# A change to a kernel

A Trainium2 kernel in raw Bass. Each change is traced through the code before it is run; then its result is given, and at the end why.

## The inputs

The reference program's inputs, by name, type and shape:

~~~text
L0_attn_x: float32 [1, 2048, 256]
L0_attn_q_a_w: float32 [682, 256]
L0_attn_q_a_ln: float32 [682]
L0_attn_q_b_w: float32 [2048, 682]
L0_attn_kv_a_w: float32 [96, 256]
L0_attn_kv_a_ln: float32 [32]
L0_attn_kv_b_w: float32 [3072, 32]
L0_attn_o_w: float32 [256, 2048]
L0_ffn_gate_w: float32 [256, 32]
L0_ffn_w_gate: float32 [32, 256, 176]
L0_ffn_w_up: float32 [32, 256, 176]
L0_ffn_w_down: float32 [32, 176, 256]
L0_ffn_sw_gate: float32 [256, 352]
L0_ffn_sw_up: float32 [256, 352]
L0_ffn_sw_down: float32 [352, 256]
L0_c: float32 [1, 256]
L0_wmod: float32 [256, 1536]
~~~

## The kernel

This version passes the check below. Parts that the changes do not touch are left out, as marked.

~~~python
from contextlib import ExitStack
import numpy as np
import concourse.bass as bass
from concourse import mybir
F32 = mybir.dt.float32
F32R = mybir.dt.float32r
F16 = mybir.dt.float16
I32 = mybir.dt.int32
U32 = mybir.dt.uint32
ALU = mybir.AluOpType
ACT = mybir.ActivationFunctionType
AX = mybir.AxisListType
ds = bass.ds
P = 128
S = 2048
D = 256
T = S // P
DK = D // P
H = 16
ROPE = 64
HALF = ROPE // 2
C = 32
QK = 128
V = 128
KA = ROPE + C
KR = C + 1
QR = 682
RT = -(-QR // P)
RL = QR - (RT - 1) * P
HC = H * C
QC = 512
E = 32
TOPK = 6
GROUPS = 4
EPG = E // GROUPS
M = 176
MH = M // 2
RW = D + 1 + TOPK
WIN = DK * 2 * M
WOUT = 2 * D
SLOT_TILES = S * TOPK // P + E
STEPS_V = 2 * 9
MX = T
SCALE = float(1.0 / np.sqrt(np.float32(QK)))
STEPS = 32
P_SCALE = 2.0 ** 14
C_SCALE = 16.0
# ... lines 48 to 53 stand in the diff
    def __call__(self, instruction):
        instruction.then_inc(self.semaphore, 1)
        self.now += 1
        self.engine.wait_ge(self.semaphore, self.before + self.now)
    def mark(self, instruction):
        instruction.then_inc(self.semaphore, 1)
        self.now += 1
    def settle(self):
        self.engine.wait_ge(self.semaphore, self.before + self.now)
    def enter(self, i, each):
        self.start, self.each = self.before + self.now, each
        self.before, self.now = self.start + i * each, 0
    def leave(self, end, unit=1):
        assert self.now == self.each * unit, (self.now, self.each, unit)
        self.before, self.now = self.start + end * self.each, 0
def program(nc, a, out):
    top = ExitStack()
    with top:
        def sb(stack, name, cols, dt=F32, parts=P):
            return stack.enter_context(nc.sbuf_tensor(name, [parts, cols], dt))
        x = sb(top, "x", T * D)
        ident = sb(top, "ident", P)
        ones = sb(top, "ones", P)
        mod = sb(top, "mod", 6 * D)
        wov = sb(top, "wov", 4 * D)
        cbar = sb(top, "cbar", T * HC)
        sizes = {"gate": DK * E, "lower": P, "limits": E * T, "numbers": 1, "tokens": T, "own": SLOT_TILES, "regions": E}
        routing = [sb(top, name, cols) for name, cols in sizes.items()]
        slots_dram = nc.dram_tensor("expert_rows", [E * S + 4 * P, RW], F32, kind="Internal").ap()
        ranked_dram = nc.dram_tensor("ranked_out", [SLOT_TILES * P + TOPK * S, D], F32, kind="Internal").ap()
        att = ExitStack()
        with att:
            hT = sb(att, "hT", DK * S)
            weff = sb(att, "weff", DK * H * KA)
            c_hi = sb(att, "c_hi", T * CP, F16)
            c_lo = sb(att, "c_lo", T * CP, F16)
            cosq = sb(att, "cosq", 2 * QC)
            sinq = sb(att, "sinq", 2 * QC)
            keys = [sb(att, name, S, F32R) for name in ("kr_hi", "kr_lo", "kc_pair", "kc_one")]
            mods_and_weights(nc, a, x, ident, ones, mod, wov, hT, weff, c_hi, c_lo, cosq, sinq, keys, cbar)
            attention(nc, hT, weff, c_hi, c_lo, cosq, sinq, keys, ident, a, routing, slots_dram, cbar)
        ffn(nc, a, x, ident, mod, wov, cbar, routing, slots_dram, ranked_dram, out)
def mods_and_weights(nc, a, x, ident, ones, mod, wov, hT, weff, c_hi, c_lo, cosq, sinq, keys, cbar):
    st = ExitStack()
    with st:
        def sb(name, cols, dt=F32):
            return st.enter_context(nc.sbuf_tensor(name, [P, cols], dt))
        def pb(name, banks=1):
            return st.enter_context(nc.psum_tensor(name, [P, 512 * banks], F32))
        def sem(name):
            return st.enter_context(nc.semaphore(name))
        ccol = sb("ccol", 3 * DK)
        cwide = sb("cwide", DK * P)
        gate_sign = sb("gate_sign", D)
        wqaT = sb("wqaT", DK * QR)
        caug = wqaT[:, 0:T * CP]
        wqa = sb("wqa", RT * D)
        lnq = sb("lnq", RT)
        wkvT = sb("wkvT", DK * KA)
        lnkv = sb("lnkv", C)
        fold = sb("fold", H * KA)
        wv = cbar[:, H * D:H * D + H * C]
        woT = cbar[:, 0:H * D]
        wqb = sb("wqb", 2 * QR)
        afold = sb("afold", RT * H * KA)
        wmod = afold[:, 0:DK * 6 * D]
        hbuf = sb("hbuf", 2 * D)
        hTb = sb("hTb", 2 * D)
        stats = sb("stats", T * 6)
        mv = sb("mv", T * 2)
# ... lines 124 to 179 left out
        def _(sp):
# ... lines 181 to 200 left out
            sp.dma_start(fold[ROPE:P, :].rearrange("p (h n) -> p h n", h=H)[:, :, ROPE:KA],
                         a["wk"].rearrange("p (h n) -> p h n", h=H)).then_inc(fold_ready, 16)
            with sp.Fori(0, H // 2) as trip_no:
# ... lines 204 to 209 left out
        def _(gp):
# ... lines 211 to 218 left out
            step(gp.tensor_copy(fold[0:ROPE, :].rearrange("p (h n) -> p h n", h=H)[:, :, 0:ROPE],
                                ident[0:ROPE, 0:ROPE].rearrange("p (h n) -> p h n", h=1).to_broadcast([ROPE, H, ROPE])))
            gp.sem_inc(consts, 4)
            for q in range(T // 4):
                base, rest = q % 2 * ROPE, (1 - q % 2) * ROPE
                cols = slice(q * QC, (q + 1) * QC)
                turned, kept = slice(base, base + ROPE), slice(rest, rest + C)
                gp.wait_ge(kraw_ready, q + 1)
                for part in (turned, slice(rest, rest + ROPE)):
                    gp.tensor_copy(kr_hi[part, cols], kraw[turned, :]).then_inc(hi_ready, 1)
# ... lines 229 to 232 left out
                for part in (turned, slice(rest, rest + ROPE)):
                    step(gp.tensor_tensor(kr_lo[part, cols], kraw[turned, :], kr_hi[turned, cols].bitcast(F32), ALU.subtract))
# ... lines 235 to 239 left out
        def _(act):
# ... lines 241 to 270 left out
            with act.Fori(0, H // 2) as trip_no:
                h = trip_no * 2
                for u in range(2):
                    act.wait_ge(a_mm, h + u + 3)
                    for r in range(RT):
                        n = P if r < RT - 1 else RL
                        src = pw[u][0:n, (r // 3) * 512 + (r % 3) * KA:(r // 3) * 512 + (r % 3 + 1) * KA]
                        last = act.activation(afold[0:n, ds((h + u) * KA + r * H * KA, KA)], src, ACT.Copy,
                                              scale=lnq[0:n, r:r + 1])
                    last.then_inc(a_used, 1)
            for c in range(3):
                for k in range(DK):
                    n = c * DK + k
                    act.wait_ge(w_mm, n + 1)
                    act.copy(weff[:, k * H * KA + c * 512:k * H * KA + (c + 1) * 512],
                             pw[n % 2][:, 0:512]).then_inc(w_used, 1)
        @block.vector
        def _(v):
# ... lines 289 to 310 left out
            for part in (1, 4):
                step(v.tensor_scalar(mod[:, part * D:(part + 1) * D], mod[:, part * D:(part + 1) * D], 1.0, None,
                                     ALU.add))
            for part in (2, 5):
                g = mod[:, part * D:(part + 1) * D]
# ... lines 316 to 356 left out
            for q in range(T // 4):
                base, rest = q % 2 * ROPE, (1 - q % 2) * ROPE
                tok = slice(q // 2 * QC, (q // 2 + 1) * QC)
                turned = slice(base, base + ROPE)
                for j in range(4):
# ... lines 362 to 366 left out
                    at_rope, at_rest = base, rest
# ... lines 368 to 379 left out
                v.tensor_copy(kraw[rest:rest + C, :], pk[0][rest:rest + C, :]).then_inc(k_used, 1)
# ... lines 381 to 407 left out
        def _(pe):
# ... lines 409 to 421 left out
            def turn(n, u):
                pe.wait_ge(h_ready, n + 1)
                for k in range(DK):
                    last = pe.transpose(pt[u][:, k * P:(k + 1) * P], hbuf[:, u * D + k * P:u * D + (k + 1) * P],
                                        ident[:, :])
                last.then_inc(ht_mm, 1)
# ... lines 428 to 439 left out
            turn(0, 0)
            with pe.Fori(0, T // 2 - 1) as trip_no:
                t = trip_no * 2
                for u in range(2):
                    turn(t + u + 1, 1 - u)
                    latents(t + u, u)
            turn(T - 1, 1)
# ... lines 447 to 465 left out
                        last = pe.matmul(pw[u][0:n, (r // 3) * 512 + (r % 3) * KA:(r // 3) * 512 + (r % 3 + 1) * KA],
                                         wqb[:, u * QR + r * P:u * QR + r * P + n],
                                         fold[:, h * KA:(h + 1) * KA], start=(r % 3 == 0), stop=True,
                                         skip_group_check=True)
                    last.then_inc(a_mm, 1)
            pe.wait_ge(a_used, H + 2)
            for n in range(3 * DK):
                c, k = n // DK, n % DK
                if n < T // 4:
                    pe.wait_ge(diag_ready, n + 1)
                    if n >= 2:
                        pe.wait_ge(rq_used, n - 1)
                    pe.matmul(pt[n % 2][:, :], ones[:, :], (rot_a, rot_b)[n % 2][:, :], start=True,
                              stop=True).then_inc(rq_mm, 1)
                if n >= 2:
                    pe.wait_ge(w_used, n - 1)
                for r in range(RT):
                    m = P if r < RT - 1 else RL
                    last = pe.matmul(pw[n % 2][:, 0:512], wqa[0:m, r * D + k * P:r * D + (k + 1) * P],
                                     afold[0:m, r * H * KA + c * 512:r * H * KA + (c + 1) * 512],
                                     start=(r == 0), stop=(r == RT - 1))
                last.then_inc(w_mm, 1)
            pe.wait_ge(k_used, T // 4 + 1)
            for g in range(4):
                if g >= 2:
                    pe.wait_ge(ov_used, g - 1)
                for j in range(4):
                    h = 4 * g + j
                    last = pe.matmul(pk[g % 2][C * j:C * (j + 1), 0:D], wv[:, h * C:(h + 1) * C],
                                     woT[:, h * D:(h + 1) * D], start=True, stop=True)
                last.then_inc(ov_mm, 1)
def attention(nc, hT, weff, c_hi, c_lo, cosq, sinq, keys, ident, a, routing, slots_dram, cbar):
    st = ExitStack()
    with st:
        def sb(name, cols, dt=F32):
            return st.enter_context(nc.sbuf_tensor(name, [P, cols], dt))
        def pb(name, cols=QC):
            return st.enter_context(nc.psum_tensor(name, [P, cols], F32))
        def sem(name):
            return st.enter_context(nc.semaphore(name))
        kr_hi, kr_lo, kc_pair, kc_one = keys
        qr_hi, qr_lo, qc_hi, qc_lo = ([sb(f"{name}{u}", QC, F32R) for u in range(2)]
                                      for name in ("qr_hi", "qr_lo", "qc_hi", "qc_lo"))
        wq = sb("wq", DK * P)
        prob = [sb(f"prob{n}", 2 * QC) for n in range(2)]
        prob_hi = [sb(f"prob_hi{n}", 2 * QC, F16) for n in range(NB)]
        prob_lo = [sb(f"prob_lo{n}", 2 * QC, F16) for n in range(NB)]
        prob_scale = sb("prob_scale", 1)
        identr = sb("identr", P, F32R)
        qr_raw = sb("qr_raw", QC)
        rot = sb("rot", QC)
        maxes = sb("maxes", 2 * MX)
        maxneg = sb("maxneg", 4 * KR, F32R)
        att_t = sb("att_t", QC)
        recip = sb("recip", 8)
        zeros = sb("zeros", 4 * RW)
        p_s = [pb("p_s0", 2 * QC), pb("p_s1", 2 * QC)]
        ring = [pb(f"ring{n}") for n in range(RING)]
        p_o = pb("p_o")
        wq_ready = sem("wq_ready")
        ring_mm = sem("ring_mm")
        ring_used = sem("ring_used")
        q_ready = sem("q_ready")
        neg_ready = sem("neg_ready")
        s_mm = sem("s_mm")
        p_ready = sem("p_ready")
        lo_ready = sem("lo_ready")
        o_mm = sem("o_mm")
        o_copied = sem("o_copied")
        zero_rows = sem("zero_rows")
        zeroed = sem("zeroed")
# ... lines 537 to 551 stand in the diff
                    places = MAX_AT[g][c][done[c] - BEGUN[g][c]:] if more else ()
                    if open_max[c]:
                        now.append(("max", c, done[c], 1))
                        open_max[c], done[c] = False, done[c] + 1
                    elif places and places[0] == at[c]:
# ... lines 557 to 570 stand in the diff
        @block.sync
        def _(sp):
            rows = slots_dram.rearrange("(n p r) d -> n p (r d)", p=P, r=4)
            sp.wait_ge(zero_rows, 3)
            with sp.Fori(0, E * S // (4 * P) + 1) as n:
                sp.dma_start(rows[ds(n, 1), :, :].rearrange("a p n -> (a p) n"), zeros[:, :]).then_inc(zeroed, 16)
            gate, lower, limits, numbers, tokens, own, regions = routing
            for k in range(DK):
                sp.dma_start(gate[:, k * E:(k + 1) * E], a["gate"][k * P:(k + 1) * P, :]).then_inc(zeroed, 16)
            for name, tensor in (("lower", lower), ("limits", limits), ("numbers", numbers), ("tokens", tokens), ("own", own),
                                 ("regions", regions)):
                sp.dma_start(tensor[:, :], a[name]).then_inc(zeroed, 16)
            sp.wait_ge(zeroed, 16 * (E * S // (4 * P) + 1 + DK + 6))
        @block.gpsimd
        def _(gp):
            gp.memset(prob_scale[:, :], float(np.log(P_SCALE))).then_inc(zero_rows, 1)
            gp.wait_ge(zero_rows, 1)
            gp.memset(maxneg[:, :].bitcast(F32), 0.0).then_inc(zero_rows, 1)
            gp.wait_ge(zero_rows, 2)
            gp.memset(zeros[:, :], 0.0).then_inc(zero_rows, 1)
            with gp.Fori(0, H) as h:
                for s in range(STEPS):
                    n = h * STEPS + s
                    gp.wait_ge(p_ready, n + 3)
                    gp.wait_ge(o_mm, n + 1)
                    gp.tensor_tensor(prob_lo[s % NB][:, :], prob[s % 2][:, :], prob_hi[s % NB][:, :],
                                     ALU.subtract).then_inc(lo_ready, 1)
        @block.scalar
        def _(act):
            w3 = weff[:, :].rearrange("p (k n) -> p k n", k=DK)
            def copy_wq(h):
                wide = wq[:, :].rearrange("p (k n) -> p k n", k=DK)
                act.copy(wide[:, :, 0:ROPE], w3[:, :, ds(h * KA, ROPE)]).then_inc(wq_ready, 1)
                for n in range(2):
                    act.copy(wide[:, :, ROPE + n * C:ROPE + (n + 1) * C],
                             w3[:, :, ds(h * KA + ROPE, C)]).then_inc(wq_ready, 1)
            def head(h, more=True):
                for s in range(STEPS):
                    n = h * STEPS + s
                    act.wait_ge(s_mm, n + 1)
                    act.wait_ge(lo_ready, n + 1)
                    act.wait_ge(o_mm, n + 1)
                    act.activation(prob[s % 2][:, :], p_s[s % 2][:, :], ACT.Exp, bias=prob_scale[:, :],
                                   scale=SCALE)
                    act.activation(prob_hi[s % NB][:, :], p_s[s % 2][:, :], ACT.Exp, bias=prob_scale[:, :],
                                   scale=SCALE).then_inc(p_ready, 1)
                    if s == 3 and more:
                        act.wait_ge(ring_mm, use_of(2 * h, "turn") + 1)
                        copy_wq(h + 1)
            act.preload_act_table(ACT.Exp)
            copy_wq(0)
            with act.Fori(0, H - 1) as h:
                head(h)
            head(H - 1, more=False)
        @block.vector
        def _(v):
            step = Chain(v, vec)
            def project_rope(half, use, bank):
                tok = slice(half * QC, (half + 1) * QC)
                v.wait_ge(ring_mm, use + 1)
                step.mark(v.tensor_tensor(qr_raw[:, :], bank[:, :], cosq[:, tok], ALU.mult))
                for n, (dst, src) in enumerate(((HALF, 0), (0, HALF), (ROPE + HALF, ROPE), (ROPE, ROPE + HALF))):
                    turned = v.tensor_tensor(rot[dst:dst + HALF, :], bank[src:src + HALF, :], sinq[src:src + HALF, tok], ALU.mult)
                    if n < 3:
                        step.mark(turned)
                turned.then_inc(ring_used, 1)
                v.wait_ge(ring_used, use + 1 + RING)
                step.settle()
                step(v.tensor_tensor(qr_raw[:, :], qr_raw[:, :], rot[:, :], ALU.add))
            def split(m, half, use, bank, first=False):
                if not first:
                    v.wait_ge(s_mm, 16 * m - 16)
                step.mark(v.tensor_copy(qr_hi[half][:, :], qr_raw[:, :]))
                v.wait_ge(ring_mm, use + 1)
                v.tensor_copy(qc_hi[half][:, :], bank[:, :]).then_inc(q_ready, 1)
                step.settle()
                step(v.tensor_tensor(qr_lo[half][:, :], qr_raw[:, :], qr_hi[half][:, :].bitcast(F32), ALU.subtract))
                v.wait_ge(q_ready, 2 * m + 1)
                v.tensor_tensor(qc_lo[half][:, :], bank[:, :], qc_hi[half][:, :].bitcast(F32), ALU.subtract).then_inc(ring_used, 1)
                v.wait_ge(ring_used, use + 1 + RING)
                v.sem_inc(q_ready, 1)
            by_tile = maxes[:, :].rearrange("p (j c k) -> p j c k", j=4, c=2)
            def maximum(c, n, m, use, bank, last):
                at = 8 * (n // 4) + 4 * c + n % 4
                v.wait_ge(ring_mm, use + 1)
                v.tensor_reduce(maxes[:, at:at + 1], bank[:, :], AX.X, ALU.max).then_inc(ring_used, 1)
                if last:
                    v.wait_ge(ring_used, use + 1 + RING)
                    v.tensor_reduce(maxneg[:, :].rearrange("p (j z) -> p j z", j=4)[:, :, 0:KR:C], by_tile, AX.X, ALU.max,
                                    negate=True).then_inc(neg_ready, 1)
                    v.wait_ge(neg_ready, m + 1)
            def rows(m, half, use, bank):
                v.wait_ge(ring_mm, use + 1)
                v.wait_ge(q_ready, 2 * m + 2)
                step.mark(v.tensor_copy(qc_lo[half][C:C + 1, :], bank[0:1, :]))
                v.tensor_copy(qc_lo[half][ROPE + C:ROPE + C + 1, :], bank[C:C + 1, :]).then_inc(ring_used, 1)
            def copy_out(m):
                v.wait_ge(o_mm, 16 * m + 16 + NB)
                v.tensor_copy(att_t[:, :], p_o[:, :]).then_inc(o_copied, 1)
            def turn(half, h, use, bank):
                v.wait_ge(ring_mm, use + 1)
                src = bank[:, :].rearrange("p (b s n) -> p b s n", b=4, s=2)
                r = recip[:, :].rearrange("p (b s n) -> p b s n", b=4, s=2)
                step(v.reciprocal(r, src[:, :, :, C:C + 1]))
                dst = cbar[:, half * 8 * HC:(half + 1) * 8 * HC].rearrange("p (s b n) -> p b s n", s=2, b=4)
                v.tensor_tensor(dst[:, :, :, ds(h * C, C)], src[:, :, :, 0:C], r.to_broadcast([P, 4, 2, C]),
                                ALU.mult).then_inc(ring_used, 1)
# ... lines 678 to 687 stand in the diff
                                maximum(c, n, m + 1, use_of(m, (c, n)), ring[PLACE[c, n] % RING], (c, n) == MAXIMA[-1])
# ... lines 689 to 699 stand in the diff
            for i, (c, n) in enumerate(MAXIMA):
                maximum(c, n, 0, 2 + i, ring[(2 + i) % RING], i == len(MAXIMA) - 1)
            rows(0, 0, USES - 2, ring[(USES - 2) % RING])
            project_rope(1, USES - 1, ring[(USES - 1) % RING])
            split(1, 1, USES, ring[USES % RING], first=True)
            half_head(0, 0, first=True)
            half_head(0, 1)
            start = step.now
            with v.Fori(1, H - 1) as h:
                step.before, step.now = start + (h - 1) * STEPS_V, 0
                half_head(h, 0)
                half_head(h, 1)
                assert step.now == STEPS_V, step.now
            step.before, step.now = start + (H - 2) * STEPS_V, 0
            half_head(H - 1, 0, after=False)
            half_head(H - 1, 1, more=False, after=False)
            copy_out(2 * H - 1)
            turn(1, H - 1, use_of(2 * H - 1, "turn", 1), ring[-1 % RING])
        @block.tensor
        def _(pe):
            for s, n in ((ring_used, RING), (p_ready, 2), (lo_ready, 2), (o_mm, NB), (o_copied, 1)):
                pe.sem_inc(s, n)
            def project(side, half, use, bank):
                pe.wait_ge(ring_used, use + 1)
                for k in range(DK):
                    for c in range(2):
                        last = pe.matmul(bank[c * ROPE:(c + 1) * ROPE, :], wq[:, k * P + side * ROPE:k * P + (side + 1) * ROPE],
                                         hT[:, k * S + (2 * half + c) * QC:k * S + (2 * half + c + 1) * QC],
                                         start=(k == 0), stop=(k == DK - 1))
                last.then_inc(ring_mm, 1)
            def project_rope(h, half, use, bank):
                pe.wait_ge(wq_ready, 3 * h + 3)
                project(0, half, use, bank)
            def project_rest(half, use, bank):
                project(1, half, use, bank)
            def maximum(c, n, part, m, half, use, bank):
                j, kc = n // 4, n % 4
                kk, qq = ((kr_hi, qr_hi), (kc_pair, qc_hi))[part]
                if part == 0:
                    if n == 0:
                        pe.wait_ge(q_ready, 2 * m + 1)
                    pe.wait_ge(ring_used, use + 1)
                b = slice(c * ROPE, (c + 1) * ROPE)
                last = pe.matmul(bank[:, :], qq[half][b, j * P:(j + 1) * P], kk[b, kc * QC:(kc + 1) * QC],
                                 start=(part == 0), stop=(part == 1))
                if part == 1:
                    last.then_inc(ring_mm, 1)
            def rows(m, use, bank):
                pe.wait_ge(neg_ready, m + 1)
                pe.wait_ge(ring_used, use + 1)
                for j in range(4):
                    last = pe.matmul(bank[0:KR, j * P:(j + 1) * P], maxneg[:, j * KR:(j + 1) * KR], identr[:, :],
                                     start=True, stop=True)
                last.then_inc(ring_mm, 1)
            def turn(m, use, bank):
                pe.wait_ge(o_copied, m + 2)
                pe.wait_ge(ring_used, use + 1)
                for b in range(4):
                    last = pe.transpose(bank[:, b * P:(b + 1) * P], att_t[:, b * P:(b + 1) * P], ident[:, :])
                last.then_inc(ring_mm, 1)
            issued = {}
            def score(c, kt, part, m, half, rows_use):
                issued[part] = issued.get(part, 0) + 1
                first_of_two = issued[part] % 2 == 1
                if part == 0 and first_of_two:
                    if kt == 0:
                        pe.wait_ge(q_ready, 2 * m + 2)
                    pe.wait_ge(p_ready, 16 * m + kt + 1)
                if part == len(PARTS) - 1 and first_of_two and kt == 0:
                    pe.wait_ge(ring_used, rows_use + 1 + RING)
                kk, qq, n = PARTS[part]
                b = slice(c * ROPE, c * ROPE + n)
                done = pe.matmul(p_s[kt % 2][:, c * QC:(c + 1) * QC], kk[b, kt * P:(kt + 1) * P], qq[half][b, :],
                                 start=(part == 0), stop=(part == len(PARTS) - 1))
                if part == len(PARTS) - 1 and not first_of_two:
                    done.then_inc(s_mm, 1)
            def weigh(kt, m):
                pe.wait_ge(lo_ready, 16 * m + kt + 3)
                if kt == 0:
                    pe.wait_ge(o_copied, m + 1)
                for part, (cc, pp) in enumerate(((c_hi, prob_hi[kt % NB]), (c_lo, prob_hi[kt % NB]),
                                                 (c_hi, prob_lo[kt % NB]))):
                    for j in range(2):
                        last = pe.matmul(p_o[j * CP:(j + 1) * CP, :], cc[:, kt * CP:(kt + 1) * CP],
                                         pp[:, j * QC:(j + 1) * QC], start=(kt == 0 and part == 0),
                                         stop=(kt == 15 and part == 2))
# ... lines 786 to 810 stand in the diff
            project_rest(0, 1, ring[1])
            for i in range(0, len(MAXIMA), 2):
                for part in range(2):
                    for k in range(2):
                        c, n = MAXIMA[i + k]
                        maximum(c, n, part, 0, 0, 2 + i + k, ring[(2 + i + k) % RING])
            rows(0, USES - 2, ring[(USES - 2) % RING])
            for kt in range(2):
                for part in range(len(PARTS)):
                    for c in range(2):
                        score(c, kt, part, 0, 0, USES - 2)
            project_rope(0, 1, USES - 1, ring[(USES - 1) % RING])
            project_rest(1, USES, ring[USES % RING])
            half_head(0, 0, first=True)
            half_head(0, 1)
            with nc.Fori(1, H - 1, engines=[pe.engine], hint_back_edge=True) as h:
                half_head(h, 0)
                half_head(h, 1)
            half_head(H - 1, 0, after=False)
            half_head(H - 1, 1, more=False, after=False)
            turn(2 * H - 1, use_of(2 * H - 1, "turn", 1), ring[-1 % RING])
def ffn(nc, a, x, ident, mod, wov, cbar, routing, slots_dram, ranked_dram, out):
    outer = ExitStack()
    with outer:
        weight = outer.enter_context(nc.sbuf_tensor("weight", [P, T * 8], F32))
        mixture(nc, a, x, ident, mod, wov, cbar, routing, weight, slots_dram, ranked_dram)
        combine(nc, x, weight, ranked_dram, out)
def mixture(nc, a, x, ident, mod, wov, cbar, routing, weight, slots_dram, ranked_dram):
    st = ExitStack()
    with st:
        def sb(name, cols, dt=F32, parts=P):
            return st.enter_context(nc.sbuf_tensor(name, [parts, cols], dt))
        def pb(name):
            return st.enter_context(nc.psum_tensor(name, [P, 512], F32))
        def sem(name):
            return st.enter_context(nc.semaphore(name))
        U = 8
        UNITS = 2 * T
        PADG = 16
        PADE = E + 8
        GROUP = ((0, 2), (2, 8), (8, 16))
        gate, lower, limits, numbers, tokens, own, regions = routing
        ones = sb("ones2", P)
        chosen_before = [regions] + [sb(f"chosen_before{n}", E) for n in range(len(GROUP))]
        ws = [sb("ws0", WIN + WOUT), sb("ws1", WIN + WOUT)]
        ctb = [sb("ctb0", HC), sb("ctb1", HC)]
        stats = sb("stats2", T * 6)
        mv = sb("mv2", T * 2)
        rstd = sb("rstd2", T)
        mcol = sb("mcol", 2 * DK)
        hall = sb("hall", T * RW)
        h2T = sb("h2T", T * D)
        sc = sb("sc", T * E)
        tmp = sb("tmp", T * E)
        chosen = sb("chosen", T * E)
        val = sb("val", T * E)
        vtop = sb("vtop", T * 8)
        slot = sb("slot", T * 8, U32)
        gpad = sb("gpad", T * PADG)
        gtop = sb("gtop", T * 8)
        gkey = sb("gkey", T * 8)
        grep = sb("grep", T * PADG)
        gmask = sb("gmask", T * GROUPS)
        gpen = sb("gpen", T * GROUPS)
        epad = sb("epad", T * PADE)
        etop = sb("etop", T * 8)
        ekey = sb("ekey", T * 8)
        erep = sb("erep", T * PADE)
        picked = sb("picked", E)
        ntiles = sb("ntiles", E)
        scan = [sb("scan0", E), sb("scan1", E)]
        texp = sb("texp", E)
        tcol = sb("tcol", 4)
        spread = sb("spread", 2 * P)
        own_slot = sb("own_slot", SLOT_TILES)
        tile_row = sb("tile_row", SLOT_TILES, I32, parts=1)
        tile_expert = sb("tile_expert", SLOT_TILES, I32, parts=1)
        wsum = sb("wsum", T)
        wn = sb("wn", T * E)
        pick = sb("pick", T * E)
        rows = [sb(f"rows{n}", RW) for n in range(U)]
        w = [sb(f"w{n}", WIN + WOUT) for n in range(U)]
        later = sb("later", TOPK)
        count = sb("count", 2)
        dest = [sb(f"dest{n}", 1, U32) for n in range(U)]
        rT = [sb("rT0", D), sb("rT1", D)]
        ex = [sb("ex0", M), sb("ex1", M)]
        hid = [sb("hid0", M), sb("hid1", M)]
        hidT = [sb("hidT0", 2 * P, parts=MH), sb("hidT1", 2 * P, parts=MH)]
        y = [sb(f"y{n}", D) for n in range(U)]
        bank = [pb(f"bank{n}") for n in range(8)]
        p_ct = p_g = bank[0:2]
        p_y = bank[2:4]
        p_t = p_h = bank[4:6]
# ... lines 905 to 958 left out
        def _(sp):
# ... lines 960 to 967 left out
            def load_rows(i, u, first=False):
# ... lines 969 to 971 left out
                sp.dma_start(rows[u][:, :], slots_dram[ds(r, P), :]).then_inc(row_ld[u], 16)
# ... lines 973 to 984 left out
        def _(gp):
# ... lines 986 to 1000 left out
            for g, (first, last) in enumerate(GROUP):
# ... lines 1002 to 1018 left out
        def _(act):
# ... lines 1020 to 1032 left out
            for t in range(T + 2):
# ... lines 1034 to 1041 left out
                for g, (first, last) in enumerate(GROUP):
# ... lines 1043 to 1092 left out
        def _(v):
# ... lines 1094 to 1167 left out
            def place(g):
# ... lines 1169 to 1179 left out
            def tile_table():
# ... lines 1181 to 1186 left out
                for i, d in enumerate((1, 2, 4, 8, 16)):
# ... lines 1188 to 1222 left out
            for t in range(T + 1):
# ... lines 1224 to 1227 left out
                for g in range(len(GROUP) - 1):
# ... lines 1229 to 1231 left out
                    if t == GROUP[g][1] + 2:
                        place(g)
# ... lines 1234 to 1240 left out
            for n in range(UNITS):
# ... lines 1242 to 1253 left out
                if n == 5:
                    place(END)
# ... lines 1256 to 1271 left out
            def address(i, u, again):
# ... lines 1273 to 1275 left out
                step(v.tensor_scalar(later[:, :], rows[u][:, D + 1:RW], own_slot[:, ds(i + u, 1)], None, ALU.is_gt))
                step(v.tensor_reduce(count[:, 0:1], later[:, :], AX.X, ALU.add))
                step(v.scalar_tensor_tensor(out=count[:, 1:2], in0=count[:, 0:1], scalar=float(S), in1=rows[u][:, D:D + 1],
# ... lines 1279 to 1292 left out
            start = step.now
            with v.Fori(1, SLOT_TILES // U - 1) as trip_no:
                step.before, step.now = start + (trip_no - 1) * 3 * U, 0
                routed_tiles(trip_no * U)
                assert step.now == 3 * U
            step.before, step.now = start + (SLOT_TILES // U - 2) * 3 * U, 0
            routed_tiles(SLOT_TILES - U, left=U)
        @block.tensor
        def _(pe):
# ... lines 1302 to 1359 left out
            for n, part in enumerate((4, 4, 3, 3)):
                c = part * D + n % 2 * P
# ... lines 1362 to 1419 left out
            def turn_rows(n, u, ring):
                pe.wait_ge(row_ld[u % U], ring)
                pe.wait_ge(r_used, n + 1)
                for k in range(DK):
                    last = pe.transpose(p_r[u % 2][:, k * P:(k + 1) * P], rows[u % U][:, k * P:(k + 1) * P], ident[:, :])
                last.then_inc(r_mm, 1)
            def gate_up(n, u, ring):
                pe.wait_ge(r_used, n + 3)
                pe.wait_ge(w_ld[u % U], ring)
# ... lines 1429 to 1446 left out
            def trip(i, u, ring, left=U):
                n = i + u
                turn_hidden(n, u)
                if left >= 3:
                    turn_rows(n + 3, u + 3, ring + (16 if u + 3 >= U else 0))
                if left >= 2:
                    gate_up(n + 2, u + 2, ring + (16 if u + 2 >= U else 0))
# ... lines 1454 to 1506 left out
def kernel(**inputs):
# ... lines 1508 to 1512 left out
    qb = given["L0_attn_q_b_w"].reshape(H, QK, QR)
# ... lines 1514 to 1516 left out
    kvb = given["L0_attn_kv_b_w"].reshape(H, QK - ROPE + V, C)
# ... lines 1518 to 1530 left out
    arrays = {
# ... lines 1532 to 1537 left out
        "wqb": qb.transpose(1, 0, 2).reshape(P, H * QR),
        "wkvT": kva.T,
        "lnkv": np.broadcast_to(given["L0_attn_kv_a_ln"], (P, C)),
        "wk": kvb[:, :QK - ROPE].transpose(1, 0, 2).reshape(QK - ROPE, H * C),
        "wv": kvb[:, QK - ROPE:].transpose(1, 0, 2).reshape(V, H * C),
        "woT": given["L0_attn_o_w"].T.reshape(H, V, D).transpose(1, 0, 2).reshape(V, H * D),
# ... lines 1544 to 1564 left out
~~~

## The check

Each version is built for the chip and then run in the instruction-level simulator with its race detector on. The run must end, and the outputs must be finite and agree with the reference within bounds. A version can fail by a data race, a semaphore race, a deadlock, NaN or inf, wrong values, a read of memory that it has not written, or a refusal by the build. The simulator fills memory that was never written with NaN and refuses most reads of bytes that still belong to an earlier tile.

## Change 1, to the kernel above

~~~diff
--- before.py
+++ after.py
@@ -48,6 +48,7 @@
 CP = 64
 NB = 8
 RING = 3
+BATCH = 2
 class Chain:
     def __init__(self, engine, semaphore):
         self.engine, self.semaphore, self.before, self.now = engine, semaphore, 0, 0
@@ -537,15 +538,15 @@
         vec = sem("vec")
         PARTS = ((kr_hi, qr_hi, ROPE), (kr_hi, qr_lo, ROPE), (kr_lo, qr_hi, ROPE), (kc_pair, qc_hi, 2 * C),
                  (kc_one, qc_lo, KR))
-        SLOTS = 4 * len(PARTS)
-        MAX_AT = (((8, 11, 14, 17), (10, 12, 15, 19)), ((0, 3, 7, 10, 13, 17), (2, 5, 8, 12, 15, 18)),
-                  ((0, 3, 6, 9, 12, 15), (1, 4, 7, 10, 13, 17)), ((), ()))
-        BEGUN = [[sum(len(MAX_AT[i][c]) for i in range(g)) for c in range(2)] for g in range(4)]
+        SLOTS = BATCH * len(PARTS)
+        MORE, LESS, NONE = ((0, 4, 7), (2, 5, 9)), ((1, 6), (3, 8)), ((), ())
+        MAX_AT = (MORE, LESS, MORE, MORE, LESS, MORE, NONE, NONE)
+        BEGUN = [[sum(len(MAX_AT[i][c]) for i in range(g)) for c in range(2)] for g in range(len(MAX_AT))]
         def plan(g, first=False, more=True, after=True):
             rounds, at, done, open_max = [], [0, 0], list(BEGUN[g]), [False, False]
             while min(at) < SLOTS or any(open_max):
                 now = []
-                aside = {(0, 8): ("turn", not first), (3, 0): ("rows", more), (3, 6): ("rope", after)}.get((g, len(rounds)))
+                aside = {(1, 0): ("turn", not first), (6, 8): ("rows", more)}.get((g, len(rounds)))
                 if aside and aside[1]:
                     now.append((aside[0], None, None, None))
                 for c in range(2):
@@ -557,14 +558,16 @@
                         now.append(("max", c, done[c], 0))
                         open_max[c] = True
                     elif at[c] < SLOTS:
-                        now.append(("score", c, 4 * g + 2 + at[c] // len(PARTS), at[c] % len(PARTS)))
+                        now.append(("score", c, BATCH * g + 2 + at[c] // len(PARTS), at[c] % len(PARTS)))
                         at[c] += 1
                 rounds.append(now)
+            if after and g in (5, 6):
+                rounds.append([({5: "rope", 6: "rest"}[g], None, None, None)])
             return rounds
-        MAXIMA = [(c, n) for g in range(4) for now in plan(g) for what, c, n, part in now if what == "max" and part == 1]
+        MAXIMA = [(c, n) for g in range(len(MAX_AT)) for now in plan(g) for what, c, n, part in now if what == "max" and part == 1]
         USES = 2 * MX + 4
-        PLACE = {"turn": 0, "rows": USES - 3, "rope": USES - 2, "rest": USES - 1}
-        PLACE.update({place: 1 + i for i, place in enumerate(MAXIMA)})
+        ORDER = ["turn", *MAXIMA, "rope", "rows", "rest"]
+        PLACE = {what: i for i, what in enumerate(ORDER)}
         def use_of(m, what, gone=0):
             return USES + USES * m + PLACE[what] - gone
         block = st.enter_context(nc.Block())
@@ -678,10 +681,10 @@
                 v.wait_ge(ring_used, use + 1 + RING)
             def half_head(h, half, first=False, more=True, after=True):
                 m = 2 * h + half
-                gone = 0 if more else 2
+                gone, early = 0 if more else 2, 0 if after else 1
                 if not first:
                     copy_out(m - 1)
-                for g in range(4):
+                for g in range(len(MAX_AT)):
                     for now in plan(g, first, more, after):
                         for what, c, n, part in now:
                             if what == "max" and part == 1:
@@ -689,11 +692,11 @@
                             elif what == "turn":
                                 turn(1 - half, h - (1 - half), use_of(m, "turn", gone), ring[-gone % RING])
                             elif what == "rows":
-                                rows(m + 1, 1 - half, use_of(m, "rows"), ring[PLACE["rows"] % RING])
+                                rows(m + 1, 1 - half, use_of(m, "rows", early), ring[(PLACE["rows"] - early) % RING])
                             elif what == "rope":
                                 project_rope(half, use_of(m, "rope"), ring[PLACE["rope"] % RING])
-                if after:
-                    split(m + 2, half, use_of(m, "rest"), ring[PLACE["rest"] % RING])
+                            elif what == "rest":
+                                split(m + 2, half, use_of(m, "rest"), ring[PLACE["rest"] % RING])
             step(v.tensor_copy(identr[:, :], ident[:, :]))
             project_rope(0, 0, ring[0])
             split(0, 0, 1, ring[1], first=True)
@@ -786,25 +789,25 @@
                 last.then_inc(o_mm, 1)
             def half_head(h, half, first=False, more=True, after=True):
                 m = 2 * h + half
-                gone = 0 if more else 2
-                for g in range(4):
+                gone, early = 0 if more else 2, 0 if after else 1
+                for g in range(len(MAX_AT)):
                     for now in plan(g, first, more, after):
                         for what, c, n, part in now:
                             if what == "score" and n < 16:
                                 score(c, n, part, m, half, None)
                             elif what == "score" and more:
-                                score(c, n - 16, part, m + 1, 1 - half, use_of(m, "rows"))
+                                score(c, n - 16, part, m + 1, 1 - half, use_of(m, "rows", early))
                             elif what == "max":
                                 maximum(c, n, part, m + 1, 1 - half, use_of(m, (c, n)), ring[PLACE[c, n] % RING])
                             elif what == "turn":
                                 turn(m - 1, use_of(m, "turn", gone), ring[-gone % RING])
                             elif what == "rows":
-                                rows(m + 1, use_of(m, "rows"), ring[PLACE["rows"] % RING])
+                                rows(m + 1, use_of(m, "rows", early), ring[(PLACE["rows"] - early) % RING])
                             elif what == "rope":
                                 project_rope(h + 1, half, use_of(m, "rope"), ring[PLACE["rope"] % RING])
-                    if g == 3 and after:
-                        project_rest(half, use_of(m, "rest"), ring[PLACE["rest"] % RING])
-                    for kt in range(4 * g, 4 * g + 4):
+                            elif what == "rest":
+                                project_rest(half, use_of(m, "rest"), ring[PLACE["rest"] % RING])
+                    for kt in range(BATCH * g, BATCH * g + BATCH):
                         weigh(kt, m)
             pe.wait_ge(zero_rows, 2)
             project_rope(0, 0, 0, ring[0])
~~~

### Trace

1. The hunks in order.
   - Constants: `BATCH = 2` is added.
   - Plan tables: `SLOTS` becomes 2·5 = 10. `MAX_AT` has eight groups, and the turn, rows and rope places move.
   - Plan tail: score index `BATCH * g + 2 + ...`. Rope is appended after group 5 and rest after group 6. `ORDER` and `PLACE` number the uses of `ring`.
   - Vector `half_head`: eight groups, an `early` offset for rows, and rest called inside the plan.
   - Tensor `half_head`: the same, with `weigh` on two key tiles a group.
   - Touched, among others: `ring[0..2]`, `ring_mm`, `ring_used`, `p_s`, `maxes`, `maxneg`, `qc_lo`, `s_mm`, `q_ready`. No allocation changes.

2. Counts. `MORE` has 3 maxima per c and `LESS` has 2: 3+2+3+3+2+3 = 16 per c, equal to `MX`. Uses are 1 turn + 32 maxima + rope + rows + rest = 36 = 2·16+4. Scores: group g issues kt 2g+2 and 2g+3; group 7 issues 16 and 17, the next half's first two. `weigh` covers 2g and 2g+1, up to 15. These agree.

3. Does the new score order starve `p_ready` or `lo_ready`? The score of kt waits for `p_ready` 16m+kt+1, with 2 preloaded, so exp kt-2 must be done. Group g needs exp 2g and 2g+1, whose scores came one group earlier. The matching exps need `o_mm` n+1 with 8 preloaded, so weigh n-8. `weigh` waits for `lo_ready` 16m+kt+3, the subtraction of that tile. No cycle closes.

4. Does rest come too early? `split(m + 2, ...)` waits for `s_mm` 16(m+2)-16 = 16m+16. Group 6 issues kt 14 and 15 of m before its appended rest, so the value is reached. Rope (place 33) is issued after group 5, rows (34) at group 6 round 8, rest (35) at its end. Group 6 has no maxima and so exactly 10 rounds, and round 8 exists. The last maximum is in group 5, so `neg_ready` m+2 can be met before rows. Vector and Tensor follow the same plan.

5. `early`. For m=30 (`after=False`) rope is absent, so rows takes use 36+1080+33, with bank 33 % 3 = 0: consistent. For m=31, turn has `gone` 2, since rope and rest of m=30 are missing. The final turn has `gone` 1. Closed by `use_of(2 * H - 1, "turn", 1)`. The Vector chain marks per half are 5 rope + 2 split + 1 rows + 1 turn = 9, matching `STEPS_V`.

6. Is turn issued where `ORDER` puts it? `ORDER = ["turn", *MAXIMA, ...]` gives turn place 0. But `(1, 0): ("turn", not first)` issues it at the start of group 1. Group 0 is `MORE`, with c=0 at 0, so its first maximum opens in round 0. Walking group 0: c=0 closes in rounds 1, 7, 11; c=1 closes in rounds 3, 8, 14. So places 1 to 6 are (0,0), (1,0), (0,1), (1,1), (0,2), (1,2), and all six are issued before turn. The old turn at (0, 8) preceded the first maximum, which sat at slot 8. So issue order and numbering now disagree.

7. Does it matter at m=0? There turn is absent; use 36 belongs to the prologue's last `project_rest`. Maxima 37 onward are in order. m=0 is sound.

8. m=1. Before it, uses 0..71 are done: `ring_mm` = 72, `ring_used` = 3+72 = 75. Turn is use 72; place p is use 72+p.
   - Tensor, place p, waits for `ring_used` 73+p. Places 1 and 2 need 74 and 75: met. Place 3 needs 76, one reduction done; place 6 needs 79, four done.
   - Vector, place p, waits for `ring_mm` 73+p, but only p maxima have been issued, giving 72+p. So it waits for the next matmul. Place 1 needs 74, which place 2's matmul gives. Place 5 needs 78, which place 6 gives.
   No deadlock so far: place p+1 needs only p-1 reductions.

9. Place 6. Tensor writes (1,2) into `ring[6 % 3]` = `ring[0]`, raising `ring_mm` to 78. Vector place 6 waits for 79. Tensor goes on to group 1, where `turn` waits for `o_copied` (m-1)+2 = 2 (preloaded 1 plus `copy_out(0)`: met) and `ring_used` 73 (at least 79: met). It then transposes `att_t` into `ring[-0 % 3]` = `ring[0]` and raises `ring_mm` to 79. Only that increment releases Vector's reduction of place 6. So `tensor_reduce(maxes[:, at:at + 1], bank[:, :], ...)` reads the transposed attention output, not scores.

10. Is this a race? The read is ordered after the turn by `ring_mm` 79. Both writers are TensorE, whose matmuls, the Trainium skill's TensorE page says, start and complete in program order. The earlier reader of bank 0, place 3, was finished, as place 6 waited for four reductions. Place 7 goes to bank 1 and needs `ring_used` 80, five reductions: the last use of bank 1, place 4, is done. Place 8 needs 81, six reductions. Place 9 returns to bank 0 at 82, six reductions plus Vector's turn. Counts then agree again. Every access is ordered: no race and no hang, just a wrong operand.

11. Does a wrong maximum harm a shift-invariant softmax? The bank holds, per token, the numerators and the denominator column that `turn` reads as `src[:, :, :, C:C + 1]`. Probabilities carry `P_SCALE` = 16384. With the correct maximum of m=0, the largest probability of each query is about 16384, so the denominator is about 16384 or more times its constant. What fills that column is left out; even a constant of 1/16 leaves about 1024.

12. The reduced maximum for query tile j=0, c=1 of m+1=2 is therefore at least in the thousands, against ordinary scores. It is negated into `maxneg`, transposed by `rows` into `qc_lo` row `ROPE + C`, and added to the scores by the `kc_one` part. With `SCALE` = 0.0884 a maximum of 16384 shifts the exponent by -1448; ln 16384 = 9.7 does not offset that. Exp gives 0. Even a shift of -90 leaves about e^-80, which float16 rounds to 0 in both `prob_hi` and `prob_lo`.

13. For those 128 queries every weight is zero, so numerators and denominator in `p_o` are zero. At m=3 `step(v.reciprocal(r, src[:, :, :, C:C + 1]))` takes 1/0 = inf, and the following multiply by 0 writes NaN into `cbar`, which feeds the output. In general the tile is corrupted by each m with both a turn and maxima, 1 to 30, though later stale values may already be NaN.

14. Remaining place: `copy_wq` waits for `use_of(2 * h, "turn") + 1`. Any use after the previous rest now meets it, and that rest is complete by then, so `wq` is not overwritten while read.

15. Forecast. The only fault found is certain on every schedule: `ring[0]` is overwritten by turn before place 6 is reduced, with every access ordered. Its consequence is a stabiliser far too large, an all-zero denominator, then inf and NaN. Finite wrong values are the lesser possibility, if the unseen denominator column were very small.

Verdict before the run: it produces NaN or inf (chance of passing: 3 in 100).

### Result

The version produced NaN or inf.

~~~text
NonfiniteError: recip has 4096 nonfinite elements, 12.5%
~~~

## Trying a fix

Step 9 found it: `turn` overwrites `ring[0]` before place 6 is reduced. The message's 12.5% of `recip` is one part in eight, matching one of its eight columns, the tile of step 13; its 4096 is not recounted. `turn` must be issued at place 0.

~~~diff
--- before.py
+++ after.py
@@ -547,5 +547,5 @@
             while min(at) < SLOTS or any(open_max):
                 now = []
-                aside = {(1, 0): ("turn", not first), (6, 8): ("rows", more)}.get((g, len(rounds)))
+                aside = {(0, 0): ("turn", not first), (6, 8): ("rows", more)}.get((g, len(rounds)))
                 if aside and aside[1]:
                     now.append((aside[0], None, None, None))
~~~

The plan appends `turn` before round 0's maximum, so both engines use place 0 first and every `ring` count agrees again. `gone` and the absent turn of m=0 already fit place 0. Tensor now waits for `o_copied` before the half's first scores, but `copy_out` needs only earlier `weigh` calls, so no cycle closes. The remaining risk is another fault in the rope, rows and rest order that the NaN hid. Chance of passing: 88 in 100.

The patched version passed the check.

The check passed, which confirms that `turn` must be issued where `ORDER` numbers it; the patched version was not run on a chip. It cures the fault, because `plan`, from which both engines build their order, now issues `turn` before the first maximum, at place 0. It gives up the change's later place for `turn`: Tensor now waits for `o_copied` before a half's first scores instead of after group 0. `ORDER` is still written by hand, so another move could repeat the slip.

## Why change 1 failed

A wait on `ring_mm` or `ring_used` checks only a count, so use numbers must follow issue order. The rule comes from the code: `use_of` takes its number from `PLACE`, while the increment belongs to whichever use is issued next. Before the change `turn` stood at (0, 8), and slot 8 was also the first maximum's slot, so place 0 was issued first. A chip would be harmed too, since the same counts release the same wrong read; not run.

The trace in hindsight. The forecast before the run of change 1 was right, and steps 6 to 9 decided it.

Step 6 is false in "c=0 closes in rounds 1, 7, 11": the third maximum opens in round 11 and closes in round 12. The order of the six maxima is unchanged, because c=1 closes in rounds 3, 8 and 14.

Steps 11 and 12 rested on the left-out contents of the denominator column. The nonfinite `recip` makes their conclusion likely. The 4096, which the try did not recount, fits the multiply's broadcast read through `r.to_broadcast([P, 4, 2, C])`: 128·8·32 = 32768 elements, of which one column of eight gives 128·32 = 4096 in a single half.

The patched version passes with only the place of `turn` moved, which bears out that the rest of the new order, rope, rows and rest included, hid no second fault that the check sees.

To carry over. When a change moves an event within a schedule that shares a ring of banks under counting semaphores, list the events in issue order and compare each with its use number and bank, including the halves where an event is absent.
